# A change to a kernel

A Trainium2 kernel in Tile for eight cores. Each change is traced through the code before it is run; then its result is given, and at the end why.

## The inputs

From the reference program:

~~~python
kernel_name = 'mk_macaron_d1_jaxref_r2_a7ff87'
~~~

The reference program's inputs, by name, type and shape, before any split over the cores:

~~~text
L0_attn_x: bfloat16 [1, 4096, 1024]
L0_attn_W_in: bfloat16 [2048, 1024]
L0_attn_conv_w: bfloat16 [1024, 4]
L0_attn_conv_b: bfloat16 [1024]
L0_attn_W_xproj: bfloat16 [96, 1024]
L0_attn_W_dt: bfloat16 [1024, 64]
L0_attn_b_dt: bfloat16 [1024]
L0_attn_A_log: bfloat16 [1024, 16]
L0_attn_Dskip: bfloat16 [1024]
L0_attn_W_out: bfloat16 [1024, 1024]
L0_ffn_weight: bfloat16 [1024, 1024]
L0_ffn_bias: bfloat16 [1024]
~~~

## The kernel

This version passes the check below.

~~~python
from contextlib import ExitStack
import concourse.bass as bass
import concourse.tile as tile
from concourse import mybir
from concourse.masks import make_identity
F32 = mybir.dt.float32
BF16 = mybir.dt.bfloat16
F16 = mybir.dt.float16
ALU = mybir.AluOpType
AF = mybir.ActivationFunctionType
AX = mybir.AxisListType
P = 128
D = 1024
KB = D // P
NST = 16
NCH = 4
CT = 1024
GROUP = [list(range(8))]
LN_EPS = 1e-5
W_EPS = 1e-10
def input_shard_spec():
    ch = ("core_a", "core_b", "hbm")
    return {
        "L0_attn_W_in": (None, ch),
        "L0_attn_W_out": (None, ch),
        "L0_ffn_weight": (None, ch),
        "L0_attn_conv_w": (ch, None),
        "L0_attn_conv_b": (ch,),
        "L0_attn_W_xproj": (None, ch),
        "L0_attn_W_dt": (ch, None),
        "L0_attn_b_dt": (ch,),
        "L0_attn_A_log": (ch, None),
        "L0_attn_Dskip": (ch,),
    }
def kernel(tc, ins, outs):
    nc = tc.nc
    ins = {k: v[tuple(slice(None) for _ in v.shape)] for k, v in ins.items()}
    outs = [o[tuple(slice(None) for _ in o.shape)] for o in outs]
    pid = nc.sync.partition_id()
    x_d = ins["L0_attn_x"].rearrange("a t d -> (a t) d")
    out_d = outs[0].rearrange("a t d -> (a t) d")
    bc_d = [nc.dram_tensor(f"bc_scratch{c}", [96, CT], F16) for c in range(NCH)]
    with ExitStack() as es:
        const = es.enter_context(tc.tile_pool(name="const", bufs=1))
        work = es.enter_context(tc.tile_pool(name="work", bufs=2))
        stage = es.enter_context(tc.tile_pool(name="stage", bufs=4))
        scanp = es.enter_context(tc.tile_pool(name="scanp", bufs=3))
        bcp = es.enter_context(tc.tile_pool(name="bcp", bufs=2))
        psw = es.enter_context(tc.tile_pool(name="psw", bufs=2, space=bass.MemoryType.PSUM))
        psy = es.enter_context(tc.tile_pool(name="psy", bufs=1, space=bass.MemoryType.PSUM))
        es.enter_context(tc.manual_schedule())
        def bank(tag, shape=(P, 512), dtp=F32):
            return psw.tile(list(shape), dtp, name="ps_" + tag, tag=tag)
        open_now = [0]
        def collective(shared_outs, body, shared_ins=(), sems=1, stream=None, gap=1):
            while open_now[0]:
                yield
            open_now[0] = 1
            with tc.collective(
                replica_groups=GROUP, shared_outs=shared_outs, shared_ins=list(shared_ins), sems=sems, stream=stream
            ) as cc:
                for _ in range(gap):
                    yield
                body(cc)
            open_now[0] = 0
            yield
        def a2a(out, in_, out_sync=None):
            def body(cc):
                inc = cc.remote_dma_broadcast_einops(
                    out, in_, remote_sem=cc.sems[0], rearrange="R P S F -> S P R F"
                )
                cc.wait_inc(cc.sems[0], inc, acquire=[out])
            return collective([out], body)
        def allgather(out, in_, stream=None):
            def body(cc):
                inc = cc.remote_dma_broadcast_einops(
                    out, in_, remote_sem=cc.sems[0], repeat="R P F -> S P R F"
                )
                cc.wait_inc(cc.sems[0], inc, acquire=[out])
            return collective([out], body, stream=stream)
        def drain(*gens):
            for g in gens:
                for _ in g:
                    pass
        wfn = bcp.tile([P, KB, P], BF16, name="wfn", tag="cc")
        nc.sync.dma_start(wfn[:], ins["L0_ffn_weight"].rearrange("(b p) i -> p b i", p=P))
        xt = [stage.tile([P, D], BF16, name="xt") for _ in range(NCH)]
        nc.sync.dma_start(xt[0][:], x_d[bass.ds(pid * P, P), :])
        winn = bcp.tile([P, 2 * KB, P], BF16, name="winn", tag="bb")
        w_in = ins["L0_attn_W_in"].rearrange("(b p) i -> p b i", p=P)
        nc.sync.dma_start(winn[:, 0:KB, :], w_in[:, 0:KB, :])
        nc.sync.dma_start(winn[:, KB:, :], w_in[:, KB:, :])
        won = bcp.tile([P, KB, P], BF16, name="won", tag="cc")
        nc.sync.dma_start(won[:], ins["L0_attn_W_out"].rearrange("(b p) i -> p b i", p=P))
        for c in range(1, NCH):
            nc.sync.dma_start(xt[c][:], x_d[bass.ds(pid * P + c * CT, P), :])
        ident = const.tile([P, P], BF16, name="ident")
        make_identity(nc, ident[:])
        ones = const.tile([P, P], F32, name="ones")
        nc.vector.memset(ones[:], 1.0)
        mhalf = const.tile([P, 1], F32, name="mhalf")
        nc.vector.memset(mhalf[:], -0.5)
        ident16 = const.tile([P, P], F16, name="ident16")
        nc.vector.tensor_copy(ident16[:], ident[:])
        acc = const.tile([P, 1], F32, name="acc")
        nc.vector.tensor_reduce(acc[:], wfn[:], axis=AX.XY, op=ALU.add, apply_absolute_value=True)
        accs = const.tile([P, 8, 1], F32, name="accs")
        drain(allgather(accs[:], acc[:]))
        def norm(halves, scale_ap, name, dtp, tag):
            st = work.tile([P, 2, 6], F32, name="st")
            for h in range(2):
                nc.vector.bn_stats(st[:, h, :], halves[h])
            mv = work.tile([P, 2], F32, name="mv")
            nc.vector.bn_aggr(mv[:], st[:])
            rs = work.tile([P, 1], F32, name="rs")
            nc.vector.tensor_scalar(rs[:], mv[:, 1:2], LN_EPS, None, ALU.add)
            nc.gpsimd.tensor_tensor(rs[:], rs[:], mhalf[:], ALU.pow)
            yield
            if scale_ap is not None:
                nc.vector.tensor_scalar(rs[:], rs[:], scale_ap, None, ALU.mult)
            xn = work.tile([P, D], dtp, name="xn", bufs=1)
            for h in range(2):
                nc.vector.tensor_scalar(
                    xn[:, h * 512 : h * 512 + 512], halves[h], mv[:, 0:1], rs[:], ALU.subtract, ALU.mult
                )
            yield
            pt = bank(tag, (P, KB, P), dtp)
            idt = ident if dtp == BF16 else ident16
            for j in range(KB):
                nc.tensor.transpose(pt[:, j, :], xn[:, j * P : j * P + P], idt[:])
            yield
            xnT = work.tile([P, KB, P], dtp, name=name)
            nc.scalar.copy(xnT[:], pt[:])
            return xnT
        wfT = const.tile([P, KB, D], BF16, name="wfT")
        winu = const.tile([P, KB, D], BF16, name="winu")
        winz = const.tile([P, KB, D], BF16, name="winz")
        woutT = const.tile([P, KB, D], BF16, name="woutT")
        def transpose_shard(src, tag):
            pt = bank("pb", (P, KB, P), BF16)
            for j in range(KB):
                nc.tensor.transpose(pt[:, j, :], src[:, j, :], ident[:])
            sh_t = work.tile([P, D], BF16, name="wsh", tag=tag, bufs=1)
            nc.scalar.copy(sh_t[:], pt[:].rearrange("p b i -> p (b i)"))
            return sh_t
        accp = bank("pc")
        nc.tensor.matmul(accp[:, :8], ones[:], accs[:, :, 0], start=True, stop=True)
        tot = const.tile([P, 1], F32, name="tot")
        nc.vector.tensor_reduce(tot[:], accp[:, :8], axis=AX.X, op=ALU.add)
        th = const.tile([P, 1], F32, name="th")
        nc.vector.tensor_scalar(th[:], tot[:], 1.0 / (D * D), W_EPS, ALU.mult, ALU.add)
        nth = const.tile([P, 1], F32, name="nth")
        nc.vector.tensor_scalar_mul(nth[:], th[:], -0.5)
        nc.vector.tensor_scalar_mul(th[:], th[:], 0.5)
        tern = work.tile([P, KB, P], BF16, name="tern", tag="xnT")
        tl = work.tile([P, KB, P], BF16, name="tl", tag="x1nT")
        nc.vector.tensor_scalar(tl[:], wfn[:], nth[:], None, ALU.is_lt)
        for h in range(2):
            sl = slice(h * 4, h * 4 + 4)
            nc.vector.scalar_tensor_tensor(tern[:, sl, :], wfn[:, sl, :], th[:, 0:1], tl[:, sl, :], ALU.is_gt, ALU.subtract)
        sh = const.tile([P, 1], F32, name="sh")
        nc.vector.tensor_scalar_mul(sh[:], tot[:], 0.5 / (D * D))
        wsh = transpose_shard(tern, "x2")
        drain(allgather(wfT[:], wsh[:], stream="w"))
        wsh = transpose_shard(winn[:, 0:KB, :], "o")
        drain(allgather(winu[:], wsh[:], stream="w"))
        def load_col(name, key, w=1):
            raw = const.tile([P, w], BF16, name=name + "_r")
            src = ins[key]
            if w == 1:
                src = src.unsqueeze(1)
            nc.scalar.dma_start(raw[:], src)
            f = const.tile([P, w], F32, name=name)
            return raw, f
        biasr = const.tile([P, D], BF16, name="biasr")
        nc.vector.memset(biasr[:], 0.0)
        nc.scalar.dma_start(biasr[0:1, :], ins["L0_ffn_bias"].unsqueeze(0))
        e0 = const.tile([P, P], BF16, name="e0")
        nc.vector.memset(e0[:], 0.0)
        nc.vector.memset(e0[0:1, :], 0.5)
        cols = {}
        for name, key, w in (
            ("cw", "L0_attn_conv_w", 4), ("cb", "L0_attn_conv_b", 1), ("bdt", "L0_attn_b_dt", 1),
            ("alog", "L0_attn_A_log", NST), ("dsk", "L0_attn_Dskip", 1),
        ):
            cols[name] = load_col(name, key, w)
        wxn = const.tile([96, P], BF16, name="wxn")
        nc.scalar.dma_start(wxn[:], ins["L0_attn_W_xproj"])
        wdn = const.tile([P, 64], BF16, name="wdn")
        nc.scalar.dma_start(wdn[:], ins["L0_attn_W_dt"])
        wxT = const.tile([P, 96], BF16, name="wxT")
        wdT = const.tile([96, P], BF16, name="wdT")
        amat = const.tile([P, NST], F32, name="amat")
        cdiag = const.tile([P, 4, P], BF16, name="cdiag")
        ddiag = const.tile([P, P], BF16, name="ddiag")
        cw, cb, bdt, alog, dsk = (cols[k][1] for k in ("cw", "cb", "bdt", "alog", "dsk"))
        def small_consts():
            for raw, f in cols.values():
                nc.vector.tensor_copy(f[:], raw[:])
            nc.scalar.activation(amat[:], alog[:], AF.Exp)
            nc.vector.tensor_scalar_mul(amat[:], amat[:], -1.0)
            for k in range(4):
                nc.vector.tensor_scalar_mul(cdiag[:, k, :], ident[:], cw[:, k : k + 1])
            nc.vector.tensor_scalar_mul(ddiag[:], ident[:], dsk[:, 0:1])
            pt = bank("pb", (P, P), BF16)
            nc.tensor.transpose(pt[:, :96], wxn[:], ident[:96, :96])
            nc.scalar.copy(wxT[:], pt[:, :96])
            pt2 = bank("pb", (P, P), BF16)
            nc.tensor.transpose(pt2[:64, :], wdn[:], ident[:])
            nc.vector.memset(wdT[:], 0.0)
            nc.scalar.copy(wdT[:64, :], pt2[:64, :])
        def halves_of(t):
            return [t[:, 0:512], t[:, 512:1024]]
        def ffn_half(src, xnT, h, tag):
            sl = slice(h * 512, h * 512 + 512)
            ps = bank(tag)
            nc.tensor.matmul(ps[:], e0[:], biasr[:, sl], start=True, stop=False)
            nc.tensor.matmul(ps[:], ident[:], src[:, sl], start=False, stop=False)
            for k in range(KB):
                nc.tensor.matmul(ps[:], xnT[:, k, :], wfT[:, k, sl], start=False, stop=(k == KB - 1))
            return ps
        x1nTs, ubufs, zTs, ucs, dts, dtus, yps = {}, {}, {}, {}, {}, {}, {}
        def proj_half(w, x1nT, h, tag):
            ps = bank(tag, (P, 4, P))
            for j in range(4):
                ob = h * 4 + j
                for k in range(KB):
                    nc.tensor.matmul(
                        ps[:, j, :], w[:, k, ob * P : ob * P + P], x1nT[:, k, :], start=(k == 0), stop=(k == KB - 1)
                    )
            return ps
        def stage_a(c):
            x1 = xt[c]
            xnT = yield from norm(halves_of(x1), sh[:, 0:1], "xnT", BF16, "pa")
            yield
            pss = [ffn_half(x1, xnT, 0, "pa")]
            yield
            pss.append(ffn_half(x1, xnT, 1, "pa"))
            nc.scalar.copy(x1[:, 0:512], pss[0][:])
            yield
            nc.scalar.copy(x1[:, 512:1024], pss[1][:])
            x1nT = yield from norm([p[:] for p in pss], None, "x1nT", F16, "pa")
            x1nTs[c] = x1nT
            yield
            uT = work.tile([P, KB, P], F16, name="uT", bufs=1)
            p0 = proj_half(winu, x1nT, 0, "pa")
            yield
            p1 = proj_half(winu, x1nT, 1, "pa")
            nc.scalar.copy(uT[:, 0:4, :], p0[:])
            yield
            nc.scalar.copy(uT[:, 4:8, :], p1[:])
            ub = work.tile([P, 16 + CT], F16, name="ub")
            ubufs[c] = ub
            yield from a2a(ub[:, 16:].rearrange("p (r f) -> p r f", r=8), uT[:])
        zps = {}
        def stage_z(c, fin=True):
            zps[c] = [proj_half(winz, x1nTs[c], 0, "pc")]
            yield
            zps[c].append(proj_half(winz, x1nTs[c], 1, "pc"))
            yield
            if fin:
                silu_z(c)
                yield
        def silu_z(c):
            zT = stage.tile([P, KB, P], F16, name="zT", bufs=3)
            zTs[c] = zT
            for h in range(2):
                nc.scalar.activation(zT[:, h * 4 : h * 4 + 4, :], zps[c][h][:], AF.Silu)
        def stage_b(c, with_z=True):
            ub = ubufs[c]
            if c == 0:
                nc.vector.memset(ub[:, 0:16], 0.0)
            else:
                nc.vector.tensor_copy(ub[:, 0:16], ubufs[c - 1][:, CT : CT + 16])
            pcv = []
            for h in range(2):
                ps = bank("pb")
                for k in range(4):
                    o = 13 + k + h * 512
                    nc.tensor.matmul(ps[:], cdiag[:, k, :], ub[:, o : o + 512], start=(k == 0), stop=(k == 3))
                pcv.append(ps)
            if with_z:
                yield from stage_z(c, False)
            else:
                yield
            uc = work.tile([P, CT], F16, name="uc")
            ucs[c] = uc
            for h in range(2):
                nc.scalar.activation(uc[:, h * 512 : h * 512 + 512], pcv[h][:], AF.Silu, bias=cb[:, 0:1])
            if with_z:
                silu_z(c)
            yield
            pxs = []
            for h in range(2):
                ps = bank("pb")
                nc.tensor.matmul(ps[:96, :], wxT[:], uc[:, h * 512 : h * 512 + 512], start=True, stop=True)
                pxs.append(ps)
            yield
            pr = work.tile([96, CT], F16, name="pr", tag="prx", bufs=1)
            for h in range(2):
                nc.scalar.copy(pr[:, h * 512 : h * 512 + 512], pxs[h][:96, :])
            shd = work.tile([12, CT], F16, name="shd", bufs=1)
            def rs_body(cc):
                inc = cc.remote_dma_broadcast_einops(
                    shd[:], pr[:], remote_sem=cc.sems[0], reduce="R (S p) f -> S p f", op=ALU.add
                )
                cc.wait_inc(cc.sems[0], inc, acquire=[shd[:]], acquire_for_writing=[pr[:]])
            yield from collective([shd[:]], rs_body, shared_ins=[pr[:]])
            xd = work.tile([96, CT], F16, name="xd", tag="prx", bufs=1)
            bcd = bc_d[c][:, :]
            def ag_body(cc):
                s0, s1 = cc.sems
                i0 = cc.remote_dma_broadcast_einops(xd[:], shd[:], remote_sem=s0, repeat="R p f -> S (R p) f")
                i1 = cc.remote_dma_broadcast_einops(bcd, shd[:], remote_sem=s1, repeat="R p f -> S (R p) f")
                cc.wait_inc(s0, i0, acquire=[xd[:]])
                cc.wait_inc(s1, i1, acquire=[bcd])
            yield from collective([xd[:], bcd], ag_body, sems=2)
            yield
            dt = work.tile([P, CT], F32, name="dt")
            dts[c] = dt
            pds = []
            for h in range(2):
                ps = bank("pb")
                nc.tensor.matmul(ps[:], wdT[:], xd[:, h * 512 : h * 512 + 512], start=True, stop=True)
                pds.append(ps)
            yield
            for h in range(2):
                nc.scalar.activation(dt[:, h * 512 : h * 512 + 512], pds[h][:], AF.Softplus, bias=bdt[:, 0:1])
            yield
            dtu = work.tile([P, CT], BF16, name="dtu")
            nc.vector.tensor_tensor(dtu[:], uc[:], dt[:], ALU.mult)
            dtus[c] = dtu
            yield
        def stage_c(c):
            py = yps[c]
            yT = work.tile([P, CT], BF16, name="yT", tag="yT", bufs=1)
            for h in range(2):
                nc.scalar.copy(yT[:, h * 512 : h * 512 + 512], py[:, h * 512 : h * 512 + 512])
            yr = work.tile([P, 8, P], BF16, name="yr", tag="yr", bufs=1)
            yield from a2a(yr[:], yT[:].rearrange("p (s f) -> p s f", s=8))
            yg = yr
            nc.vector.tensor_tensor(yg[:], yr[:], zTs[c][:], ALU.mult)
            yield
            x2 = work.tile([P, D], BF16, name="x2", tag="x2", bufs=1)
            pss = []
            for h in range(2):
                sl = slice(h * 512, h * 512 + 512)
                ps = bank("pc")
                nc.tensor.matmul(ps[:], ident[:], xt[c][:, sl], start=True, stop=False)
                for k in range(KB):
                    nc.tensor.matmul(ps[:], yg[:, k, :], woutT[:, k, sl], start=False, stop=(k == KB - 1))
                pss.append(ps)
                if h == 1:
                    nc.scalar.copy(x2[:, 0:512], pss[0][:])
                yield
            nc.scalar.copy(x2[:, 512:1024], pss[1][:])
            xnT = yield from norm(halves_of(x2), sh[:, 0:1], "xnT", BF16, "pc")
            yield
            o = work.tile([P, D], BF16, name="o", tag="o", bufs=1)
            p0 = ffn_half(x2, xnT, 0, "pc")
            yield
            p1 = ffn_half(x2, xnT, 1, "pc")
            nc.scalar.copy(o[:, 0:512], p0[:])
            yield
            nc.scalar.copy(o[:, 512:1024], p1[:])
            for h in range(2):
                sl = slice(h * 512, h * 512 + 512)
                og = work.tile([P, 8, 512], BF16, name="og", bufs=1)
                yield from allgather(og[:], o[:, sl])
                nc.sync.dma_start(
                    out_d[c * CT : c * CT + CT, sl].rearrange("(r p) f -> p r f", p=P), og[:]
                )
        bbs, ccs, das, bs, hcs, hstate = {}, {}, {}, {}, {}, {}
        NG = NCH * NST
        def load_bb(q):
            if q >= NG // 4:
                return
            c, n = q // 4, q % 4 * 4
            bb = bcp.tile([P, 4, CT], F16, name="bb", tag="bb")
            nc.sync.dma_start(bb[:], bc_d[c][64 + n : 68 + n, :].partition_broadcast(P))
            bbs[q] = bb
        def load_cc(q):
            if q >= NG // 4:
                return
            c, n = q // 4, q % 4 * 4
            cc = bcp.tile([P, 4, CT], F16, name="cc", tag="cc")
            nc.sync.dma_start(cc[:], bc_d[c][80 + n : 84 + n, :].partition_broadcast(P))
            ccs[q] = cc
        def pre(g):
            if g >= NG:
                return
            c, n = g // NST, g % NST
            da = scanp.tile([P, CT], F32, name="da", bufs=4)
            nc.scalar.activation(da[:], dts[c][:], AF.Exp, scale=amat[:, n : n + 1])
            das[g] = da
            b = scanp.tile([P, CT], BF16, name="b", bufs=4)
            eng = nc.gpsimd if n % 8 in (2, 4, 7) else nc.vector
            eng.tensor_tensor(b[:], dtus[c][:], bbs[g // 4][:, n % 4, :], ALU.mult)
            bs[g] = b
        def scan(g):
            c, n = g // NST, g % NST
            if n == 0:
                hstate[c] = work.tile([P, NST], F32, name="hs")
            hh = scanp.tile([P, CT], BF16, name="hh")
            init = 0.0 if c == 0 else hstate[c - 1][:, n : n + 1]
            nc.vector.tensor_tensor_scan(hh[:], das.pop(g)[:], bs.pop(g)[:], init, ALU.mult, ALU.add)
            hc = scanp.tile([P, CT], BF16, name="hc", bufs=4)
            nc.gpsimd.tensor_tensor(hc[:], hh[:], ccs[g // 4][:, n % 4, :], ALU.mult)
            if c < NCH - 1:
                nc.gpsimd.tensor_copy(hstate[c][:, n : n + 1], hh[:, CT - 1 : CT])
            hcs[g] = hc
        def ysum(g):
            c, n = g // NST, g % NST
            if n == 0:
                py = psy.tile([P, CT], F32, name="py")
                yps[c] = py
                for h in range(2):
                    sl = slice(h * 512, h * 512 + 512)
                    nc.tensor.matmul(py[:, sl], ddiag[:], ucs[c][:, sl], start=True, stop=False)
            hc = hcs.pop(g)
            for h in range(2):
                sl = slice(h * 512, h * 512 + 512)
                nc.tensor.matmul(yps[c][:, sl], ident[:], hc[:, sl], start=False, stop=(n == NST - 1))
        def seq(*gens):
            for g in gens:
                yield from g
        def step(gens):
            for g in list(gens):
                if next(g, StopIteration) is StopIteration:
                    gens.remove(g)
        small_consts()
        drain(stage_a(0))
        b0 = stage_b(0, with_z=False)
        a1 = stage_a(1)
        for _ in range(4):
            next(b0)
        live = [b0, a1]
        rest = []
        def weights_late():
            w1 = transpose_shard(winn[:, KB:, :], "yT")
            w2 = transpose_shard(won, "yr")
            yield
            yield from allgather(winz[:], w1[:], stream="w")
            yield from allgather(woutT[:], w2[:], stream="w")
        while b0 in live:
            step(live)
        load_bb(0)
        load_cc(0)
        pre(0)
        pre(1)
        sides = live
        wl = weights_late()
        for g in range(NG + 2):
            c, n = g // NST, g % NST
            if n % 4 == 2 and g < NG:
                load_bb(g // 4 + 1)
                load_cc(g // 4 + 1)
            pre(g + 2)
            if g < NG:
                scan(g)
            if g >= 2:
                ysum(g - 2)
            if c == 0:
                if n == 0:
                    sides = [seq(a1, stage_a(2)), wl]
                if n == 5:
                    sides.insert(0, seq(stage_z(0), stage_b(1)))
                if n < 6:
                    step(sides)
            elif c < NCH and n == 0:
                if c + 1 < NCH:
                    sides.insert(0, stage_b(c + 1))
                if c + 2 < NCH:
                    sides.append(stage_a(c + 2))
            if n == 1 and c >= 1:
                sides.append(stage_c(c - 1))
            step(sides)
            if c < NCH and n == 13:
                drain(*[s for s in sides[:1]]) if c + 1 < NCH else None
        drain(*sides)
~~~

## The check

Each version is built for the chip and then run in the instruction-level simulator with its race detector on. The run must end, and the outputs must be finite and agree with the reference within bounds. A version can fail by a data race, a semaphore race, a deadlock, NaN or inf, wrong values, a read of memory that it has not written, or a refusal by the build. The simulator fills memory that was never written with NaN and refuses most reads of bytes that still belong to an earlier tile. Tile gives a tile its slot at its first write; tiles of one tag take their slots in the order in which the code first writes them, while other ready work may be reordered; a deadlock over slots is found when the kernel is built.

## Change 1, to the kernel above

~~~diff
--- before.py
+++ after.py
@@ -51,37 +51,91 @@
         es.enter_context(tc.manual_schedule())
         def bank(tag, shape=(P, 512), dtp=F32):
             return psw.tile(list(shape), dtp, name="ps_" + tag, tag=tag)
-        open_now = [0]
-        def collective(shared_outs, body, shared_ins=(), sems=1, stream=None, gap=1):
-            while open_now[0]:
-                yield
-            open_now[0] = 1
+        free = {"PE": 0.0, "ACT": 0.0, "DVE": 0.0, "POOL": 0.0, "DMA": 0.0}
+        ev = {}
+        land = {"m": 0.0, "w": 0.0}
+        agents = []
+        state = {"lock": None, "table": None}
+        HOP = 0.2
+        class Op:
+            def __init__(self, eng, dur=0.0, deps=(), sets=None, lat=0.0, table=None, lock=None, unlock=None, at=0.0):
+                self.alts = [(eng, dur, 0.0)] if isinstance(eng, str) else eng
+                self.deps, self.sets, self.lat, self.table = deps, sets, lat, table
+                self.lock, self.unlock, self.at = lock, unlock, at
+        class Agent:
+            def __init__(self, gen, prio):
+                self.gen, self.prio, self.last = gen, prio, 0.0
+                self.req = next(gen)
+            def best(self):
+                r = self.req
+                t = max(self.last if r.deps == () else 0.0, r.at)
+                for d in r.deps:
+                    if d not in ev:
+                        return None
+                    t = max(t, ev[d])
+                if r.lock is not None:
+                    if state["lock"] is not None:
+                        return None
+                    t = max(t, land[r.lock])
+                out = None
+                for eng, dur, pen in r.alts:
+                    d = dur
+                    if eng == "ACT" and r.table and r.table != state["table"]:
+                        d += 1.3
+                    start = max(t, free[eng])
+                    key = start + d + pen
+                    if out is None or key < out[0]:
+                        out = (key, start, d, eng)
+                return out
+        chosen = {}
+        def run(until=None):
+            while agents:
+                pick = None
+                for a in agents:
+                    b = a.best()
+                    if b is None:
+                        continue
+                    k = (b[1], a.prio)
+                    if pick is None or k < pick[0]:
+                        pick = (k, a, b)
+                assert pick is not None, [a.req.deps for a in agents]
+                _, a, (_, start, d, eng) = pick
+                r = a.req
+                free[eng] = start + d
+                a.last = start + d + r.lat + HOP
+                if r.sets:
+                    ev[r.sets] = a.last
+                if eng == "ACT" and r.table:
+                    state["table"] = r.table
+                if r.lock is not None:
+                    state["lock"] = a
+                if r.unlock:
+                    state["lock"] = None
+                    land[r.unlock] = a.last
+                chosen["eng"] = eng
+                try:
+                    a.req = next(a.gen)
+                except StopIteration:
+                    agents.remove(a)
+        def collective(shared_outs, body, name, lat=2.2, shared_ins=(), sems=1, stream=None, after=None):
+            yield Op("POOL", 0.15, deps=(after,) if after else (), lat=1.2, lock=stream or "m")
             with tc.collective(
                 replica_groups=GROUP, shared_outs=shared_outs, shared_ins=list(shared_ins), sems=sems, stream=stream
             ) as cc:
-                for _ in range(gap):
-                    yield
+                yield Op("POOL", 0.15, sets=name, lat=lat, unlock=stream or "m")
                 body(cc)
-            open_now[0] = 0
-            yield
-        def a2a(out, in_, out_sync=None):
+        def send_op(out, in_, acquire=None, **kw):
             def body(cc):
-                inc = cc.remote_dma_broadcast_einops(
-                    out, in_, remote_sem=cc.sems[0], rearrange="R P S F -> S P R F"
-                )
+                inc = cc.remote_dma_broadcast_einops(out, in_, remote_sem=cc.sems[0], **kw)
                 cc.wait_inc(cc.sems[0], inc, acquire=[out])
-            return collective([out], body)
-        def allgather(out, in_, stream=None):
-            def body(cc):
-                inc = cc.remote_dma_broadcast_einops(
-                    out, in_, remote_sem=cc.sems[0], repeat="R P F -> S P R F"
-                )
-                cc.wait_inc(cc.sems[0], inc, acquire=[out])
-            return collective([out], body, stream=stream)
-        def drain(*gens):
-            for g in gens:
-                for _ in g:
-                    pass
+            return body
+        def a2a(out, in_, name, after=None):
+            return collective([out], send_op(out, in_, rearrange="R P S F -> S P R F"), name, after=after)
+        def allgather(out, in_, name, stream=None, lat=4.0, after=None):
+            return collective([out], send_op(out, in_, repeat="R P F -> S P R F"), name, stream=stream, lat=lat, after=after)
+        def drain(g):
+            for _ in g:
+                pass
         wfn = bcp.tile([P, KB, P], BF16, name="wfn", tag="cc")
         nc.sync.dma_start(wfn[:], ins["L0_ffn_weight"].rearrange("(b p) i -> p b i", p=P))
         xt = [stage.tile([P, D], BF16, name="xt") for _ in range(NCH)]
@@ -105,31 +159,42 @@
         acc = const.tile([P, 1], F32, name="acc")
         nc.vector.tensor_reduce(acc[:], wfn[:], axis=AX.XY, op=ALU.add, apply_absolute_value=True)
         accs = const.tile([P, 8, 1], F32, name="accs")
-        drain(allgather(accs[:], acc[:]))
-        def norm(halves, scale_ap, name, dtp, tag):
-            st = work.tile([P, 2, 6], F32, name="st")
+        drain(allgather(accs[:], acc[:], "accs"))
+        def norm(halves, scale_ap, name, dtp, tag, key, on_act, deps=()):
+            yield Op("DVE", 1.65, deps=deps)
+            st = work.tile([P, 2, 6], F32, name="st" + tag)
             for h in range(2):
                 nc.vector.bn_stats(st[:, h, :], halves[h])
-            mv = work.tile([P, 2], F32, name="mv")
+            mv = work.tile([P, 2], F32, name="mv" + tag)
             nc.vector.bn_aggr(mv[:], st[:])
-            rs = work.tile([P, 1], F32, name="rs")
+            rs = work.tile([P, 1], F32, name="rs" + tag)
             nc.vector.tensor_scalar(rs[:], mv[:, 1:2], LN_EPS, None, ALU.add)
+            yield Op("POOL", 0.45)
             nc.gpsimd.tensor_tensor(rs[:], rs[:], mhalf[:], ALU.pow)
-            yield
+            yield Op("DVE", 0.4 if on_act else 0.9)
             if scale_ap is not None:
                 nc.vector.tensor_scalar(rs[:], rs[:], scale_ap, None, ALU.mult)
-            xn = work.tile([P, D], dtp, name="xn", bufs=1)
-            for h in range(2):
-                nc.vector.tensor_scalar(
-                    xn[:, h * 512 : h * 512 + 512], halves[h], mv[:, 0:1], rs[:], ALU.subtract, ALU.mult
-                )
-            yield
+            xn = work.tile([P, D], dtp, name="xn" + tag, bufs=1)
+            if on_act:
+                nm = work.tile([P, 1], F32, name="nm" + tag)
+                nc.vector.tensor_scalar(nm[:], mv[:, 0:1], -1.0, rs[:], ALU.mult, ALU.mult)
+                yield Op("ACT", 1.0)
+                for h in range(2):
+                    nc.scalar.activation(
+                        xn[:, h * 512 : h * 512 + 512], halves[h], AF.Identity, bias=nm[:], scale=rs[:]
+                    )
+            else:
+                for h in range(2):
+                    nc.vector.tensor_scalar(
+                        xn[:, h * 512 : h * 512 + 512], halves[h], mv[:, 0:1], rs[:], ALU.subtract, ALU.mult
+                    )
+            yield Op("PE", 0.7)
             pt = bank(tag, (P, KB, P), dtp)
             idt = ident if dtp == BF16 else ident16
             for j in range(KB):
                 nc.tensor.transpose(pt[:, j, :], xn[:, j * P : j * P + P], idt[:])
-            yield
-            xnT = work.tile([P, KB, P], dtp, name=name)
+            yield Op("ACT", 0.9, sets=key)
+            xnT = work.tile([P, KB, P], dtp, name=name, bufs=2 if name == "x1nT" else 1)
             nc.scalar.copy(xnT[:], pt[:])
             return xnT
         wfT = const.tile([P, KB, D], BF16, name="wfT")
@@ -152,7 +217,7 @@
         nth = const.tile([P, 1], F32, name="nth")
         nc.vector.tensor_scalar_mul(nth[:], th[:], -0.5)
         nc.vector.tensor_scalar_mul(th[:], th[:], 0.5)
-        tern = work.tile([P, KB, P], BF16, name="tern", tag="xnT")
+        tern = work.tile([P, KB, P], BF16, name="tern", tag="xnTa", bufs=1)
         tl = work.tile([P, KB, P], BF16, name="tl", tag="x1nT")
         nc.vector.tensor_scalar(tl[:], wfn[:], nth[:], None, ALU.is_lt)
         for h in range(2):
@@ -161,9 +226,11 @@
         sh = const.tile([P, 1], F32, name="sh")
         nc.vector.tensor_scalar_mul(sh[:], tot[:], 0.5 / (D * D))
         wsh = transpose_shard(tern, "x2")
-        drain(allgather(wfT[:], wsh[:], stream="w"))
-        wsh = transpose_shard(winn[:, 0:KB, :], "o")
-        drain(allgather(winu[:], wsh[:], stream="w"))
+        drain(allgather(wfT[:], wsh[:], "wfT", stream="w"))
+        wsh = transpose_shard(winn[:, 0:KB, :], "xnTc")
+        drain(allgather(winu[:], wsh[:], "winu", stream="w"))
+        wshz = transpose_shard(winn[:, KB:, :], "yT")
+        wsho = transpose_shard(won, "yr")
         def load_col(name, key, w=1):
             raw = const.tile([P, w], BF16, name=name + "_r")
             src = ins[key]
@@ -229,73 +296,80 @@
                         ps[:, j, :], w[:, k, ob * P : ob * P + P], x1nT[:, k, :], start=(k == 0), stop=(k == KB - 1)
                     )
             return ps
-        def stage_a(c):
+        def stage_a(c, gate=()):
+            k = f"a{c}"
             x1 = xt[c]
-            xnT = yield from norm(halves_of(x1), sh[:, 0:1], "xnT", BF16, "pa")
-            yield
+            xnT = yield from norm(halves_of(x1), sh[:, 0:1], "xnTa", BF16, "pa", k + "xn", False, deps=gate)
+            yield Op("PE", 2.9, deps=(k + "xn", "wfT"), sets=k + "f0")
             pss = [ffn_half(x1, xnT, 0, "pa")]
-            yield
+            yield Op("PE", 2.9, deps=(k + "xn",), sets=k + "f1")
             pss.append(ffn_half(x1, xnT, 1, "pa"))
+            yield Op("ACT", 0.5, deps=(k + "f0",))
             nc.scalar.copy(x1[:, 0:512], pss[0][:])
-            yield
+            yield Op("ACT", 0.5, deps=(k + "f1",))
             nc.scalar.copy(x1[:, 512:1024], pss[1][:])
-            x1nT = yield from norm([p[:] for p in pss], None, "x1nT", F16, "pa")
+            x1nT = yield from norm([p[:] for p in pss], None, "x1nT", F16, "pa", k + "x1n", True, deps=(k + "f1",))
             x1nTs[c] = x1nT
-            yield
             uT = work.tile([P, KB, P], F16, name="uT", bufs=1)
+            yield Op("PE", 2.6, deps=(k + "x1n", "winu"), sets=k + "u0")
             p0 = proj_half(winu, x1nT, 0, "pa")
-            yield
+            yield Op("PE", 2.6, deps=(k + "x1n",), sets=k + "u1")
             p1 = proj_half(winu, x1nT, 1, "pa")
+            yield Op("ACT", 0.5, deps=(k + "u0",))
             nc.scalar.copy(uT[:, 0:4, :], p0[:])
-            yield
+            yield Op("ACT", 0.5, deps=(k + "u1",), sets=k + "u")
             nc.scalar.copy(uT[:, 4:8, :], p1[:])
             ub = work.tile([P, 16 + CT], F16, name="ub")
             ubufs[c] = ub
-            yield from a2a(ub[:, 16:].rearrange("p (r f) -> p r f", r=8), uT[:])
+            yield from a2a(ub[:, 16:].rearrange("p (r f) -> p r f", r=8), uT[:], k + "ub", after=k + "u")
         zps = {}
-        def stage_z(c, fin=True):
-            zps[c] = [proj_half(winz, x1nTs[c], 0, "pc")]
-            yield
-            zps[c].append(proj_half(winz, x1nTs[c], 1, "pc"))
-            yield
+        def stage_z(c, fin, gate=()):
+            k = f"z{c}"
+            yield Op("PE", 2.6, deps=gate + ("winz",), sets=k + "0")
+            zps[c] = [proj_half(winz, x1nTs[c], 0, "pa")]
+            yield Op("PE", 2.6, sets=k + "1")
+            zps[c].append(proj_half(winz, x1nTs[c], 1, "pa"))
             if fin:
+                yield Op("ACT", 1.14, table="silu", sets=k)
                 silu_z(c)
-                yield
         def silu_z(c):
             zT = stage.tile([P, KB, P], F16, name="zT", bufs=3)
             zTs[c] = zT
             for h in range(2):
                 nc.scalar.activation(zT[:, h * 4 : h * 4 + 4, :], zps[c][h][:], AF.Silu)
-        def stage_b(c, with_z=True):
+        def stage_b(c, with_z=True, gate=()):
+            k = f"b{c}"
+            yield Op("DVE", 0.1, deps=gate + (f"a{c}ub",))
             ub = ubufs[c]
             if c == 0:
                 nc.vector.memset(ub[:, 0:16], 0.0)
             else:
                 nc.vector.tensor_copy(ub[:, 0:16], ubufs[c - 1][:, CT : CT + 16])
+            yield Op("PE", 2.6, sets=k + "cv")
             pcv = []
             for h in range(2):
                 ps = bank("pb")
-                for k in range(4):
-                    o = 13 + k + h * 512
-                    nc.tensor.matmul(ps[:], cdiag[:, k, :], ub[:, o : o + 512], start=(k == 0), stop=(k == 3))
+                for kk in range(4):
+                    o = 13 + kk + h * 512
+                    nc.tensor.matmul(ps[:], cdiag[:, kk, :], ub[:, o : o + 512], start=(kk == 0), stop=(kk == 3))
                 pcv.append(ps)
-            if with_z:
-                yield from stage_z(c, False)
-            else:
-                yield
+            yield Op(
+                "ACT", 2.3 if with_z else 1.14, table="silu", deps=(k + "cv",) + ((f"z{c}1",) if with_z else ()),
+                sets=k + "silu",
+            )
             uc = work.tile([P, CT], F16, name="uc")
             ucs[c] = uc
             for h in range(2):
                 nc.scalar.activation(uc[:, h * 512 : h * 512 + 512], pcv[h][:], AF.Silu, bias=cb[:, 0:1])
             if with_z:
                 silu_z(c)
-            yield
+            yield Op("PE", 0.6)
             pxs = []
             for h in range(2):
                 ps = bank("pb")
                 nc.tensor.matmul(ps[:96, :], wxT[:], uc[:, h * 512 : h * 512 + 512], start=True, stop=True)
                 pxs.append(ps)
-            yield
+            yield Op("ACT", 1.0, sets=k + "pr")
             pr = work.tile([96, CT], F16, name="pr", tag="prx", bufs=1)
             for h in range(2):
                 nc.scalar.copy(pr[:, h * 512 : h * 512 + 512], pxs[h][:96, :])
@@ -305,7 +379,7 @@
                     shd[:], pr[:], remote_sem=cc.sems[0], reduce="R (S p) f -> S p f", op=ALU.add
                 )
                 cc.wait_inc(cc.sems[0], inc, acquire=[shd[:]], acquire_for_writing=[pr[:]])
-            yield from collective([shd[:]], rs_body, shared_ins=[pr[:]])
+            yield from collective([shd[:]], rs_body, k + "rs", lat=2.5, shared_ins=[pr[:]])
             xd = work.tile([96, CT], F16, name="xd", tag="prx", bufs=1)
             bcd = bc_d[c][:, :]
             def ag_body(cc):
@@ -314,167 +388,166 @@
                 i1 = cc.remote_dma_broadcast_einops(bcd, shd[:], remote_sem=s1, repeat="R p f -> S (R p) f")
                 cc.wait_inc(s0, i0, acquire=[xd[:]])
                 cc.wait_inc(s1, i1, acquire=[bcd])
-            yield from collective([xd[:], bcd], ag_body, sems=2)
-            yield
-            dt = work.tile([P, CT], F32, name="dt")
-            dts[c] = dt
+            yield from collective([xd[:], bcd], ag_body, k + "ag", lat=3.0, sems=2)
+            yield Op("PE", 0.6)
             pds = []
             for h in range(2):
                 ps = bank("pb")
                 nc.tensor.matmul(ps[:], wdT[:], xd[:, h * 512 : h * 512 + 512], start=True, stop=True)
                 pds.append(ps)
-            yield
+            yield Op("ACT", 1.14, table="softplus", sets=k + "dt")
+            dt = work.tile([P, CT], F32, name="dt")
+            dts[c] = dt
             for h in range(2):
                 nc.scalar.activation(dt[:, h * 512 : h * 512 + 512], pds[h][:], AF.Softplus, bias=bdt[:, 0:1])
-            yield
+            yield Op("DVE", 1.14, sets=k + "dtu")
             dtu = work.tile([P, CT], BF16, name="dtu")
             nc.vector.tensor_tensor(dtu[:], uc[:], dt[:], ALU.mult)
             dtus[c] = dtu
-            yield
         def stage_c(c):
+            k = f"c{c}"
+            yield Op("ACT", 1.0, deps=(f"y{c * NST + NST - 1}",), sets=k + "y")
             py = yps[c]
             yT = work.tile([P, CT], BF16, name="yT", tag="yT", bufs=1)
             for h in range(2):
                 nc.scalar.copy(yT[:, h * 512 : h * 512 + 512], py[:, h * 512 : h * 512 + 512])
             yr = work.tile([P, 8, P], BF16, name="yr", tag="yr", bufs=1)
-            yield from a2a(yr[:], yT[:].rearrange("p (s f) -> p s f", s=8))
-            yg = yr
-            nc.vector.tensor_tensor(yg[:], yr[:], zTs[c][:], ALU.mult)
-            yield
+            yield from a2a(yr[:], yT[:].rearrange("p (s f) -> p s f", s=8), k + "a2a")
+            yield Op("DVE", 0.7, deps=(k + "a2a", f"z{c}" if c < 2 else f"b{c}silu"), sets=k + "yg")
+            nc.vector.tensor_tensor(yr[:], yr[:], zTs[c][:], ALU.mult)
             x2 = work.tile([P, D], BF16, name="x2", tag="x2", bufs=1)
             pss = []
             for h in range(2):
                 sl = slice(h * 512, h * 512 + 512)
+                yield Op("PE", 2.7, deps=(k + "yg", "woutT"), sets=k + f"o{h}")
                 ps = bank("pc")
                 nc.tensor.matmul(ps[:], ident[:], xt[c][:, sl], start=True, stop=False)
-                for k in range(KB):
-                    nc.tensor.matmul(ps[:], yg[:, k, :], woutT[:, k, sl], start=False, stop=(k == KB - 1))
+                for kk in range(KB):
+                    nc.tensor.matmul(ps[:], yr[:, kk, :], woutT[:, kk, sl], start=False, stop=(kk == KB - 1))
                 pss.append(ps)
-                if h == 1:
-                    nc.scalar.copy(x2[:, 0:512], pss[0][:])
-                yield
-            nc.scalar.copy(x2[:, 512:1024], pss[1][:])
-            xnT = yield from norm(halves_of(x2), sh[:, 0:1], "xnT", BF16, "pc")
-            yield
-            o = work.tile([P, D], BF16, name="o", tag="o", bufs=1)
+            for h in range(2):
+                yield Op("ACT", 0.5, deps=(k + f"o{h}",), sets=k + f"x{h}")
+                nc.scalar.copy(x2[:, h * 512 : h * 512 + 512], pss[h][:])
+            xnT = yield from norm(halves_of(x2), sh[:, 0:1], "xnTc", BF16, "pc", k + "xn", False, deps=(k + "x1",))
+            o = x2
+            yield Op("PE", 2.9, deps=(k + "xn",), sets=k + "f0")
             p0 = ffn_half(x2, xnT, 0, "pc")
-            yield
+            yield Op("PE", 2.9, deps=(k + "xn",), sets=k + "f1")
             p1 = ffn_half(x2, xnT, 1, "pc")
-            nc.scalar.copy(o[:, 0:512], p0[:])
-            yield
-            nc.scalar.copy(o[:, 512:1024], p1[:])
-            for h in range(2):
+            for h, p in enumerate((p0, p1)):
+                yield Op("ACT", 0.5, deps=(k + f"f{h}",), sets=k + f"e{h}")
+                nc.scalar.copy(o[:, h * 512 : h * 512 + 512], p[:])
                 sl = slice(h * 512, h * 512 + 512)
                 og = work.tile([P, 8, 512], BF16, name="og", bufs=1)
-                yield from allgather(og[:], o[:, sl])
+                yield from allgather(og[:], o[:, sl], k + f"g{h}", lat=4.0)
+                yield Op("DMA", 3.2, lat=2.0)
                 nc.sync.dma_start(
                     out_d[c * CT : c * CT + CT, sl].rearrange("(r p) f -> p r f", p=P), og[:]
                 )
         bbs, ccs, das, bs, hcs, hstate = {}, {}, {}, {}, {}, {}
         NG = NCH * NST
-        def load_bb(q):
-            if q >= NG // 4:
-                return
-            c, n = q // 4, q % 4 * 4
-            bb = bcp.tile([P, 4, CT], F16, name="bb", tag="bb")
-            nc.sync.dma_start(bb[:], bc_d[c][64 + n : 68 + n, :].partition_broadcast(P))
-            bbs[q] = bb
-        def load_cc(q):
-            if q >= NG // 4:
-                return
-            c, n = q // 4, q % 4 * 4
-            cc = bcp.tile([P, 4, CT], F16, name="cc", tag="cc")
-            nc.sync.dma_start(cc[:], bc_d[c][80 + n : 84 + n, :].partition_broadcast(P))
-            ccs[q] = cc
-        def pre(g):
-            if g >= NG:
-                return
-            c, n = g // NST, g % NST
-            da = scanp.tile([P, CT], F32, name="da", bufs=4)
-            nc.scalar.activation(da[:], dts[c][:], AF.Exp, scale=amat[:, n : n + 1])
-            das[g] = da
-            b = scanp.tile([P, CT], BF16, name="b", bufs=4)
-            eng = nc.gpsimd if n % 8 in (2, 4, 7) else nc.vector
-            eng.tensor_tensor(b[:], dtus[c][:], bbs[g // 4][:, n % 4, :], ALU.mult)
-            bs[g] = b
-        def scan(g):
-            c, n = g // NST, g % NST
-            if n == 0:
-                hstate[c] = work.tile([P, NST], F32, name="hs")
-            hh = scanp.tile([P, CT], BF16, name="hh")
-            init = 0.0 if c == 0 else hstate[c - 1][:, n : n + 1]
-            nc.vector.tensor_tensor_scan(hh[:], das.pop(g)[:], bs.pop(g)[:], init, ALU.mult, ALU.add)
-            hc = scanp.tile([P, CT], BF16, name="hc", bufs=4)
-            nc.gpsimd.tensor_tensor(hc[:], hh[:], ccs[g // 4][:, n % 4, :], ALU.mult)
-            if c < NCH - 1:
-                nc.gpsimd.tensor_copy(hstate[c][:, n : n + 1], hh[:, CT - 1 : CT])
-            hcs[g] = hc
-        def ysum(g):
-            c, n = g // NST, g % NST
-            if n == 0:
-                py = psy.tile([P, CT], F32, name="py")
-                yps[c] = py
+        def loads_agent():
+            for q in range(NG // 4):
+                c, n = q // 4, q % 4 * 4
+                deps = (f"b{c}ag",)
+                yield Op("DMA", 3.2, deps=deps + ((f"b_{4 * q - 5}",) if q >= 2 else ()), lat=2.0, sets=f"bb{q}")
+                bb = bcp.tile([P, 4, CT], F16, name="bb", tag="bb")
+                nc.sync.dma_start(bb[:], bc_d[c][64 + n : 68 + n, :].partition_broadcast(P))
+                bbs[q] = bb
+                yield Op("DMA", 3.2, deps=deps + ((f"hc{4 * q - 5}",) if q >= 2 else ()), lat=2.0, sets=f"cc{q}")
+                cc = bcp.tile([P, 4, CT], F16, name="cc", tag="cc")
+                nc.sync.dma_start(cc[:], bc_d[c][80 + n : 84 + n, :].partition_broadcast(P))
+                ccs[q] = cc
+        NDA, NB, NHH, NHC = 4, 4, 3, 4
+        def da_agent():
+            for g in range(NG):
+                c, n = g // NST, g % NST
+                yield Op(
+                    "ACT", 1.04, deps=(f"b{c}dt",) + ((f"s{g - NDA}",) if g >= NDA else ()), table="exp", sets=f"da{g}"
+                )
+                da = scanp.tile([P, CT], F32, name="da", bufs=NDA)
+                nc.scalar.activation(da[:], dts[c][:], AF.Exp, scale=amat[:, n : n + 1])
+                das[g] = da
+        def b_agent():
+            for g in range(NG):
+                c, n = g // NST, g % NST
+                yield Op(
+                    [("POOL", 2.13, 0.0), ("DVE", 0.6, 2.0)],
+                    deps=(f"b{c}dtu", f"bb{g // 4}") + ((f"s{g - NB}",) if g >= NB else ()), sets=f"b_{g}",
+                )
+                eng = nc.gpsimd if chosen["eng"] == "POOL" else nc.vector
+                b = scanp.tile([P, CT], BF16, name="b", bufs=NB)
+                eng.tensor_tensor(b[:], dtus[c][:], bbs[g // 4][:, n % 4, :], ALU.mult)
+                bs[g] = b
+        def s_agent():
+            for g in range(NG):
+                c, n = g // NST, g % NST
+                yield Op(
+                    "DVE", 2.26, deps=(f"da{g}", f"b_{g}") + ((f"hc{g - NHH}",) if g >= NHH else ()), sets=f"s{g}"
+                )
+                if n == 0 and c < NCH - 1:
+                    hstate[c] = work.tile([P, NST], F32, name="hs")
+                hh = scanp.tile([P, CT], BF16, name="hh", bufs=NHH)
+                init = 0.0 if c == 0 else hstate[c - 1][:, n : n + 1]
+                nc.vector.tensor_tensor_scan(hh[:], das.pop(g)[:], bs.pop(g)[:], init, ALU.mult, ALU.add)
+                hcs[g] = hh
+        def hc_agent():
+            for g in range(NG):
+                c, n = g // NST, g % NST
+                yield Op(
+                    "POOL", 2.2, deps=(f"s{g}", f"cc{g // 4}") + ((f"y{g - NHC}",) if g >= NHC else ()), sets=f"hc{g}"
+                )
+                hh = hcs[g]
+                hc = scanp.tile([P, CT], BF16, name="hc", bufs=NHC)
+                nc.gpsimd.tensor_tensor(hc[:], hh[:], ccs[g // 4][:, n % 4, :], ALU.mult)
+                if c < NCH - 1:
+                    nc.gpsimd.tensor_copy(hstate[c][:, n : n + 1], hh[:, CT - 1 : CT])
+                hcs[g] = hc
+        def y_agent():
+            for g in range(NG):
+                c, n = g // NST, g % NST
+                yield Op("PE", 0.6, deps=(f"hc{g}",) + ((f"c{c - 1}y",) if n == 0 and c else ()), sets=f"y{g}")
+                if n == 0:
+                    py = psy.tile([P, CT], F32, name="py")
+                    yps[c] = py
+                    for h in range(2):
+                        sl = slice(h * 512, h * 512 + 512)
+                        nc.tensor.matmul(py[:, sl], ddiag[:], ucs[c][:, sl], start=True, stop=False)
+                hc = hcs.pop(g)
                 for h in range(2):
                     sl = slice(h * 512, h * 512 + 512)
-                    nc.tensor.matmul(py[:, sl], ddiag[:], ucs[c][:, sl], start=True, stop=False)
-            hc = hcs.pop(g)
-            for h in range(2):
-                sl = slice(h * 512, h * 512 + 512)
-                nc.tensor.matmul(yps[c][:, sl], ident[:], hc[:, sl], start=False, stop=(n == NST - 1))
+                    nc.tensor.matmul(yps[c][:, sl], ident[:], hc[:, sl], start=False, stop=(n == NST - 1))
         def seq(*gens):
             for g in gens:
                 yield from g
-        def step(gens):
-            for g in list(gens):
-                if next(g, StopIteration) is StopIteration:
-                    gens.remove(g)
+        def start_of(c):
+            return (f"s{c * NST}",)
         small_consts()
-        drain(stage_a(0))
-        b0 = stage_b(0, with_z=False)
-        a1 = stage_a(1)
-        for _ in range(4):
-            next(b0)
-        live = [b0, a1]
-        rest = []
-        def weights_late():
-            w1 = transpose_shard(winn[:, KB:, :], "yT")
-            w2 = transpose_shard(won, "yr")
-            yield
-            yield from allgather(winz[:], w1[:], stream="w")
-            yield from allgather(woutT[:], w2[:], stream="w")
-        while b0 in live:
-            step(live)
-        load_bb(0)
-        load_cc(0)
-        pre(0)
-        pre(1)
-        sides = live
-        wl = weights_late()
-        for g in range(NG + 2):
-            c, n = g // NST, g % NST
-            if n % 4 == 2 and g < NG:
-                load_bb(g // 4 + 1)
-                load_cc(g // 4 + 1)
-            pre(g + 2)
-            if g < NG:
-                scan(g)
-            if g >= 2:
-                ysum(g - 2)
-            if c == 0:
-                if n == 0:
-                    sides = [seq(a1, stage_a(2)), wl]
-                if n == 5:
-                    sides.insert(0, seq(stage_z(0), stage_b(1)))
-                if n < 6:
-                    step(sides)
-            elif c < NCH and n == 0:
-                if c + 1 < NCH:
-                    sides.insert(0, stage_b(c + 1))
-                if c + 2 < NCH:
-                    sides.append(stage_a(c + 2))
-            if n == 1 and c >= 1:
-                sides.append(stage_c(c - 1))
-            step(sides)
-            if c < NCH and n == 13:
-                drain(*[s for s in sides[:1]]) if c + 1 < NCH else None
-        drain(*sides)
+        ev["wfT"], ev["winu"] = 8.0, 14.0
+        ev["start"] = 0.0
+        az = seq(
+            stage_a(0, gate=("start",)),
+            stage_a(1, gate=("b0cv",)),
+            stage_z(0, True, gate=start_of(0)),
+            stage_z(1, True, gate=start_of(0)),
+            stage_a(2, gate=start_of(0)),
+            stage_z(2, False, gate=start_of(1)),
+            stage_a(3, gate=("b2silu",)),
+            stage_z(3, False, gate=start_of(2)),
+        )
+        bch = seq(
+            stage_b(0, False),
+            stage_b(1, False, gate=("b0dtu",)),
+            stage_b(2, True, gate=start_of(1)),
+            stage_b(3, True, gate=start_of(2)),
+        )
+        wch = seq(
+            allgather(winz[:], wshz[:], "winz", stream="w", lat=7.0, after="s0"),
+            allgather(woutT[:], wsho[:], "woutT", stream="w", lat=7.0),
+        )
+        for gen, prio in (
+            (bch, 0), (seq(*(stage_c(c) for c in range(NCH))), 1), (az, 2), (s_agent(), 3), (hc_agent(), 4),
+            (b_agent(), 5), (da_agent(), 6), (y_agent(), 7), (loads_agent(), 8), (wch, 2),
+        ):
+            agents.append(Agent(gen, prio))
+        run()
~~~

### Trace

**1. Hunks, in order.**
- The `open_now` helpers become a build-time model: `Op`, `Agent`, `ev`, `run`, one lock and `chosen`. It only sets emission order and, through `chosen`, the engine of each b product. `collective` keeps one yield inside the open context.
- `norm`: tags become `stpa/stpc`, `mvpa/mvpc`, `rspa/rspc`, `xnpa/xnpc` and new `nmpa`. An ACT Identity path is added. `xnT` splits into `xnTa`/`xnTc` with one buffer each; `x1nT` keeps two.
- Weights: `tern` moves to tag `xnTa` and the winu shard to `xnTc`. `wshz`/`wsho` (tags `yT`/`yr`) are made earlier.
- `stage_a/z/b/c`: `Op` gates are added, z projections move from `pc` to `pa`, and `o = x2` drops tag `o`.
- The main loop becomes agents for loads, da, b, s, hc and y, joined by `seq` chains.

**2. Agent mechanics.** `Agent.__init__` runs to the first yield. `run` picks an op, records `ev`, then calls `next`, which emits the code after that yield. An op is eligible only if every `d in ev`. Can an event exist before its code is emitted? `ev[r.sets]` is set and `a.req = next(a.gen)` follows in the same turn, so another agent sees the event only after emission. `chosen["eng"]` is also set just before `next`, so `b_agent` reads its own choice.

**3. Lock.** The first yield of `collective` takes the lock. The second has empty deps and is therefore always eligible; it releases the lock, then `body(cc)` runs and the context closes before any other agent is picked. Contexts never nest. The early `drain` calls ignore the Ops and leave `state` untouched. Every core runs the same deterministic model, so collective order agrees between cores.

**4. Can the model's assert fire?**
- a0 starts on `start`; `wfT` and `winu` are preset.
- b0 needs `a0ub`, a1 needs `b0cv`, and b1 needs `b0dtu` and `a1ub`.
- s0 needs `da0` and `b_0`. `winz` follows `s0`, and z0, z1 and a2 follow in turn.
- b2 needs `s16` and `a2ub`; its silu needs `z21`, whose gate is `s16`. a3 needs `b2silu`.
- b3 needs `s32` and `a3ub`; z3 needs `s32`.
- s16 needs hc13, which needs y9. y16 needs `c0y`, which needs y15. y32 needs `c1y`, after c0 ends; c0 needs `z0` and `woutT`.

There is no cycle. Names such as `z1`+`0` = `z10`, `b_0` and `b0cv` do not collide, since chunks run 0 to 3.

**5. Scan rings.**
- `da` and `b` have 4 slots: g=4 waits on `s0`, g=63 on `s59`.
- `hh` has 3: s3 waits on `hc0`, whose turn also emits the hstate copy.
- `hc` has 4: hc4 waits on `y0`.
- `bb` has 2: for q=2 the gate is `b_3`, the last reader of bb0 (4q-5 = 3); for q=15 it is `b_55`, the last reader of bb13. `cc` uses `hc` with the same index.
- Before these, tag `cc` held wfn and won, and tag `bb` held winn; all their reads come earlier in the code.

Every slot's last reader is thus emitted before its next writer.

**6. Scan state.** Scan 16+n reads `hstate[0][:, n]`, and s16 requires hc13, past hc0. Scan 31 requires hc28, past hc15. `hs2` takes the slot of hs0 at its first write in hc32, after s31. No column is read unwritten.

**7. Chunk buffers with two slots.**
- `x1nT`: tl, chunks 0, 1, 2, 3. The chain emits z0 and z1 before a2 and z2 before a3, so the old readers are in place.
- `ub2` replaces ub0, whose last read is b1's 16-column copy. That copy is eligible at `a1ub` and `b0dtu` with priority 0, while a2 still has z0, z1 and its own compute ahead. `ub3` replaces ub1 after `b2silu`, past b2's copy.
- `uc2`, `dt2`, `dtu2` follow `s16`, which implies y9, da16 and b_16; chunk 0's readers (y0, da15, b_15) are emitted. Chunk 3 behaves alike under `s32`.

**8. `zT` has three slots for four chunks.** zT3 takes zT0's slot in b3, after `s32`. Is c0's `yg` read earlier? No event names this. hc19 needs y15, so scans stop near 22 until y15 is issued. Ten more scans at 2.26 are at least 22 units, then z3 adds over 5. c0's a2a needs about 4 plus turns on the lock, and `z0` is old by then. The margin is ample, so the read comes first.

**9. Shared shards.** Could `yT` or `yr` be rewritten before wshz/wsho are sent? winz asks at `s0`, woutT about 8 to 10 units later, with priority 2 on POOL. c0 writes yT only after y15, more than 30 units later. Both sends are emitted first.

**10. PSUM.** `pa`, `pb`, `pc` at 2 banks each plus `py` at 2 make 8. In stage_a the norm's `pt` takes `pss[0]`'s bank after the copy, bn_stats and Identity reads are all emitted. z2's two `pa` banks live until `silu_z(2)`; a3 is gated on `b2silu`, so nothing takes them sooner. py1 waits on `c0y`. Tile serialises engines sharing a bank.

**11. New operands.** `nm = mean * -1 * rs` with an immediate and a [P,1] scalar is legal on VectorE. Identity with pointer bias and scale gives rs·x − mean·rs, the same norm; the Trainium skill's ScalarE page gives `func(scale * in + bias)` with per-partition operands, and ScalarE may read PSUM. The F16 output goes to SBUF.

**12. `o = x2`.** Both ffn halves and the norm are emitted before x2 is overwritten, so the ACT writes are ordered after the PE reads by Tile. Half 1's copy touches other bytes than half 0's send. The next x2 follows both gathers, as the old `o` did. The internals of the send are left out.

**13. SBUF bytes per partition, 32-byte padding.** const 71616. work: statistics 576, xn 4096, xnTa/c 4096, x1nT 4096, uT 2048, ub 4160, uc 4096, prx and shd 4096, dt 8192, dtu 4096, yT/yr/x2 6144, og 8192, hs 128, total 54016. stage 14336, scanp 38912, bcp 32768. The sum is 211648 against about 212,800 (about 208 KiB usable, by the Trainium skill's SBUF page), leaving about 1,200. The old sum was 320 less: second xn +2048, `o` −2048, statistics +320. It fits; a hidden reservation is not printed.

**14. Weighing.** No slot is taken before its last reader is emitted, no event cycle exists, and arithmetic is unchanged. The riskiest new access is zT3's write into zT0's slot, closed in order by b3's `gate=start_of(2)` and y16's `c0y` dependency. The tight SBUF total is the other risk. The forecast is that the version passes.

Verdict before the run: it passes the check (chance of passing: 80 in 100).

### Result

The version passed the check.

## Why change 1 passed

A near version deadlocked:

~~~text
concourse.bass_interp.DeadlockException: Deadlock detected!
Tile py_885 (needed by I-886, InstMatmult from kernel.py::515) is waiting for a slot of tag 'py' (without tag= or offset=, a tile's tag is its name) of pool 'psy' (bufs=1); all of that tag's slots are held by py_648.
Tile yr_880 (needed by I-881, InstRemoteDMABroadcastHostgenTriggerAnt from kernel.py::122) is waiting for a slot of tag 'yr' (without tag= or offset=, a tile's tag is its name) of pool 'work' (bufs=1); all of that tag's slots are held by wsh_224.
[cut]
~~~

From that version to this one:

~~~diff
--- before.py
+++ after.py
@@ -548,5 +548,5 @@
         for gen, prio in (
             (bch, 0), (seq(*(stage_c(c) for c in range(NCH))), 1), (az, 2), (s_agent(), 3), (hc_agent(), 4),
-            (b_agent(), 5), (da_agent(), 6), (y_agent(), 7), (loads_agent(), 8), (wch, 9),
+            (b_agent(), 5), (da_agent(), 6), (y_agent(), 7), (loads_agent(), 8), (wch, 2),
         ):
             agents.append(Agent(gen, prio))
~~~

The build-time order can most easily break at the two shards that borrow stage_c's tags. `wshz = transpose_shard(winn[:, KB:, :], "yT")` and `wsho = transpose_shard(won, "yr")` fill single-slot tags, and only the `winz` and `woutT` gathers read them. Those gathers must be emitted before chunk 0's `yT` and `yr` are first written.

`run` picks by `k = (b[1], a.prio)`: earliest model start, then priority. When POOL is backed up, the waiting hc (4), b (5, where it picks POOL over DVE) and weight ops all start at `free["POOL"]`, so priority decides. `(wch, 2)` goes ahead of both: `winz` follows `s0`, `woutT` roughly 9 model units later, while y15 is at least 15 scans of 2.26 (33.9) after s0.

The near version differs only in `(wch, 9)`, which loses every such tie. Its message says yr_880, needed by the remote broadcast from line 122 (`with tc.collective(`), waits while wsh_224 holds tag `yr`. wsh_224 is `wsho`: `transpose_shard` names its tile wsh, and only the call for `won` passes tag `yr`. As only wch's priority differs from the passing version, its gather must have been emitted behind that broadcast. py_885 waits on py_648, likely the next chunk's `py` behind chunk 0's; the link between the two is in the cut part. The rule, one slot and first writes in code order, comes from the stated check and the message.

On a chip. No chip run of this version is shown, and a pass in the simulator leaves that open.

The trace in hindsight. The forecast was right. Step 9 decided it: it names the `yT`/`yr` shards, "priority 2 on POOL" and the gap before y15, which recounts as 15 × 2.26 = 33.9. It did not ask what a lower priority would do.

Two statements of step 14 are off. It says zT3's write is "closed in order by b3's `gate=start_of(2)` and y16's `c0y` dependency". `c0y` is set before chunk 0's a2a and its `yg` read, and s32 needs da32 and b_32 from b2 and, on the hc side, only hc29 and through it y25, so neither names that read. Step 8's own "No event names this" is the true fact; its closure is a timing estimate. Step 14's "arithmetic is unchanged" is too strong: by step 11 the second norm of `stage_a` now computes rs·x − mean·rs on ScalarE, equal in algebra but not in rounding.

The byte total recounts to 211648. The result settles the SBUF fit and shows that the zT order did not deadlock in this build. Step 12 rested partly on unprinted send internals.

To carry over. When a build-time scheduler emits Tile code and a one-slot tag is lent to an early tile, check that its reader is emitted before the tag's next writer, including who wins ties on a saturated engine.
